# A change to a kernel

A Trainium2 kernel in raw Bass for eight cores. Each change is traced through the code before it is run; then its result is given, and at the end why.

## The inputs

The reference program's inputs, by name, type and shape, before any split over the cores:

~~~text
L0_attn_x: float32 [32, 512, 256]
L0_attn_ln_w: float32 [256]
L0_attn_ln_b: float32 [256]
L0_attn_w_xproj: float32 [256, 192]
L0_attn_w_dt: float32 [64, 256]
L0_attn_b_dt: float32 [256]
L0_attn_A_log: float32 [256, 64]
L0_attn_Dp: float32 [256]
L0_attn_w_out: float32 [256, 256]
L0_ffn_Win: float32 [256, 64]
L0_ffn_bin_: float32 [64]
L0_ffn_W1: float32 [64, 16]
L0_ffn_b1: float32 [64, 16]
L0_ffn_W2: float32 [64, 16]
L0_ffn_b2: float32 [64]
L0_ffn_Wout: float32 [64, 256]
L0_ffn_bout: float32 [256]
~~~

## The kernel

This version passes the check below. Parts that the changes do not touch are left out, as marked.

~~~python
import concourse.bass as bass
from concourse import mybir
from contextlib import ExitStack
F32 = mybir.dt.float32
BF16 = mybir.dt.bfloat16
ALU = mybir.AluOpType
ACT = mybir.ActivationFunctionType
AX = mybir.AxisListType
class Signal:
    def __init__(self, handle, per_tile, tiles):
        self.handle, self.per_tile, self.tiles = handle, per_tile, tiles
class Step:
# ... lines 13 to 15 left out
    def of(self, signal, tile, count=None):
        per = signal.per_tile
        value = min(per * (self.r + tile) + (per if count is None else count), per * signal.tiles)
        return (signal.handle, value) if value > 0 else (self.setup.handle, 1)
def build(nc, x, per_row, x_proj, dt_proj, out_proj, bout, out, NS, M, INNER):
    TOKENS, D = x.shape
    P = 128
    H2 = D // P
    RANK = dt_proj.shape[0] - 1
    SEQ = 512
    TILES = TOKENS // P
    TC = 64
    CHUNKS = TOKENS // TC
    SEQ_TILES = SEQ // P
    G = 4
# ... lines 31 to 37 left out
    NK = INNER // 2
    EPS = 1e-5
    WEIGHT_LOADS = 4
# ... lines 41 to 56 stand in the diff
        def sb(name, shape, dt=F32):
            return ctx.enter_context(nc.sbuf_tensor(name, shape, dt))
        def sig(name, per_tile=1):
            return Signal(ctx.enter_context(nc.semaphore(name)), per_tile, TILES)
        delta_dram = nc.dram_tensor("delta_parts", (TILES, PARTS, P * P), BF16, kind="Internal").ap()
        dx_dram = nc.dram_tensor("dx_parts", (TILES, PARTS, P * P), BF16, kind="Internal").ap()
        b_dram = nc.dram_tensor("b_parts", (TILES, PARTS, P * P), BF16, kind="Internal").ap()
# ... lines 64 to 72 left out
        x_ln = sb("x_ln", [P, D])
        x_hat = sb("x_hat", [P, D])
        xn_t = sb("xn_t", [P, 2, H2, P])
        xd_t = sb("xd_t", [P, RING, H2, P])
        sp_t = sb("sp_t", [P, H2, P])
        sp_ln = sb("sp_ln", [P, H2, P])
        sp_e = sb("sp_e", [P, H2, P])
        sp_u = sb("sp_u", [P, H2, P])
        sp_c = sb("sp_c", [P, H2, P])
        sp_r = sb("sp_r", [P, H2, P])
# ... lines 83 to 88 stand in the diff
        z_t = sb("z_t", [P, H2, P])
# ... lines 90 to 108 stand in the diff
        def parts_of(packed, shapes):
            views, at = [], 0
# ... lines 111 to 116 left out
        A_log_sb, by_half, by_pair, b1w2, b2_bin = parts_of(
            per_row_sb, ((H2, NS), (3, H2), (3, NK), (2, INNER), (1, 2)))
        x_proj_sb = sb("x_proj_sb", list(x_proj.shape))
# ... lines 120 to 126 stand in the diff
        input_ps = ps("input_ps", [P, 1024])
        y_ps = ps("y_ps", [P, 512])
        tr_ps = ps("tr_ps", [P, 512])
        proj_ps = ps("proj_ps", [P, 512])
        post_ps = ps("post_ps", [P, 512])
        (per_row_loaded, weights_loaded, ident_zeroed, ident_made, rows_zeroed, a_rows_zeroed, c_zeroed,
         setup_dve, setup_act, setup_done, a_split, a_written, a_loaded, ffn_setup, ffn_biased, diag_made,
# ... lines 134 to 149 left out
        b_written = sig("b_written", 64)
        delta_written = sig("delta_written", 32)
        dx_written = sig("dx_written", 64)
        delta_loaded = [sig(f"delta_loaded{h}", 128) for h in range(2)]
        rows_loaded = [sig(f"rows_loaded{k}", 128) for k in range(2)]
# ... lines 155 to 183 stand in the diff
        hidden_made = sig("hidden_made", NK)
        g_summed = sig("g_summed")
        g_made = sig("g_made")
        f_summed = sig("f_summed")
        out_made = sig("out_made")
        out_stored = sig("out_stored", 16)
        def is_tile(j):
            return 0 <= j < TILES
# ... lines 192 to 215 left out
        def x1_of(st, tile):
            return x1 if st.r + tile < TILES - 1 else x_in
        def run_finish(finish, st, slot):
# ... lines 219 to 221 left out
            for s in LAST_TILE.get(slot, ()) if st.r == TILES else ():
                finish(Step(TILES + 1), s)
        def run_steps(step):
            for i in range(-LEAD, TILES + LAG):
                step(Step(i))
        def every_part_thrice(dram):
            return dram.unsqueeze(1).broadcast_to([PARTS, 3, dram.shape[1]])
        def all_parts_thrice(dram):
# ... lines 230 to 239 stand in the diff
            eng.wait_ge(*st.of(softplus_steps, OLD, 1))
            eng.tensor_tensor(sp_c[:, :, :], sp_c[:, :, :], sp_r[:, :, :], ALU.mult).then_inc(softplus_steps.handle, 1)
            eng.wait_ge(*st.of(softplus_steps, OLD, 2))
            eng.tensor_tensor(sp_c[:, :, :], sp_ln[:, :, :], sp_c[:, :, :], ALU.subtract)\
               .then_inc(softplus_steps.handle, 1)
# ... lines 245 to 271 stand in the diff
        def _(sp):
            sp.dma_start(x_in[:, :], x[0:P, :]).then_inc(x_loaded.handle, 16)
# ... lines 274 to 280 stand in the diff
                for h in range(H2):
                    sp.dma_start(a_dram[:, 3 * h:3 * h + 3, :].rearrange("o a (p c) -> p (o a) c", c=P),
                                 b_parts[:, :, h, :]).then_inc(a_written.handle, 16)
                sp.wait_ge(a_written.handle, 16 * H2)
                sp.wait_ge(a_rows_zeroed.handle, 1)
                for g in range(G):
                    sp.dma_start(a_rows[32 * g:32 * g + TERMS, :, :].rearrange("p q c -> p (q c)"),
                                 all_parts_thrice(a_dram[0, :, g * QD * P:(g + 1) * QD * P])
                                 ).then_inc(a_loaded.handle, 16)
            def load_delta(st, k, half):
                if not is_chunk(2 * st.r + k):
                    return
                sp.wait_ge(*st.of(exponent_filled, 0, 8 * (k - 1) + 4 * (half + 1)))
# ... lines 294 to 298 left out
            def load_b(st, k):
                if not is_chunk(2 * st.r + 2 + k):
                    return
                sp.wait_ge(*st.of(b_written, 1))
                sp.wait_ge(*st.of(input_filled, 0, 8 * k + 8))
# ... lines 304 to 308 left out
            def load_dx(st, k):
                if not is_chunk(2 * st.r + 2 + k):
                    return
                sp.wait_ge(*st.of(dx_written, 1))
                sp.wait_ge(*st.of(input_filled, 0, 8 * k + 8))
                for g in range(G):
                    lo = (2 * g + k) * QT * P
                    sp.dma_start(dx_rows[32 * g:32 * g + TERMS, k, g, :, :].rearrange("p q c -> p (q c)"),
# ... lines 317 to 336 stand in the diff
                                 ).then_inc(dx_written.handle, 16)
            def load_x(tile):
                sp.dma_start(x_in[:, :], x[tile * P:(tile + 1) * P, :]).then_inc(x_loaded.handle, 16)
            def step(st):
# ... lines 341 to 343 left out
                if first:
                    sp.wait_ge(rows_zeroed.handle, 1)
# ... lines 346 to 348 left out
                if first:
                    sp.wait_ge(*st.of(delta_written, 1))
                    for half in range(2):
# ... lines 352 to 358 stand in the diff
                    write_b(Step(-2))
                if is_tile(r - 1):
                    sp.wait_ge(*st.of(x1_steps, -2, 1))
                    sp.dma_start(x_res[:, :], x[(r - 1) * P:r * P, :]).then_inc(res_loaded.handle, 16)
                load_b(st, 1)
                load_dx(st, 1)
                if is_tile(r - 2):
                    sp.wait_ge(*st.of(out_made, -2))
                    sp.dma_start(out[(r - 2) * P:(r - 1) * P, :], y_out[:, :]).then_inc(out_stored.handle, 16)
                if not first:
                    sp.wait_ge(*st.of(delta_written, 1))
# ... lines 370 to 385 left out
        def _(pe):
            mm = pe.matmul
            pe.wait_ge(setup_done.handle, 1)
            pe.wait_ge(weights_loaded.handle, 16 * WEIGHT_LOADS)
            def exponent(st, k, s):
# ... lines 391 to 397 left out
                for q in range(4 * s, 4 * s + 4):
                    last = mm(exponent_of(st, k, s)[:, (q % 4) * G * TC:(q % 4 + 1) * G * TC], a_rows[:, q, :],
                              delta_rows[:, s // 4, :, q % (QD // 2), :], start=True, stop=True)
                last.then_inc(exponent_filled.handle, 1)
            def scan_input(st, k, s):
# ... lines 403 to 407 left out
                for n in range(2):
                    q = 2 * s + n
                    last = mm(filled[:, n * 512:(n + 1) * 512], b_rows[:, kn, q, :],
                              dx_rows[:, kn, :, q, :], start=True, stop=True)
                last.then_inc(input_filled.handle, 1)
            def last_y_sum(st, part):
# ... lines 414 to 418 left out
                for q in range(QT):
                    for g in range(G):
                        t = QT * g + q
                        last = mm(input_ps[32 * g:32 * g + 32, ch], c_cols[:, 1, t, :], state[:, 1, ch, 1 + G * q + g],
                                  start=(q == 0), stop=(q == QT - 1))
                if part == LAST_Y_PARTS - 1:
                    last.then_inc(y_summed.handle, 1)
            def turn_y(st, k):
                pe.wait_ge(*st.of(y_copied, 0, k - 1))
# ... lines 428 to 433 stand in the diff
                kp = (k + 1) % 2
                if s == 0:
                    pe.wait_ge(*st.of(c_placed, 0, 2 * k))
                    pe.wait_ge(*st.of(y_copied, 0, k - 1))
                    pe.wait_ge(*st.of(scanned, 0, 8 * k))
                for n in range(2):
                    for g in range(G):
                        t = QT * g + 2 * s + n
                        last = mm(y_ps[32 * g:32 * g + 32, 0:P], c_cols[:, kp, t, :], state[:, kp, :, 1 + G * (2 * s + n) + g],
                                  start=(s == 0 and n == 0), stop=(s == UNITS - 1 and n == 1))
                if s == UNITS - 1:
                    last.then_inc(y_summed.handle, 1)
            def step(st):
                r = st.r
                if r == 0:
                    pe.wait_ge(a_loaded.handle, 16 * G)
                if r == LAG:
                    pe.wait_ge(ffn_ready.handle, 1)
                for k in range(2):
                    for s in range(UNITS):
# ... lines 454 to 467 left out
                            scan_input(st, 1, unit)
                        prepare(st, UNITS * k + s)
# ... lines 470 to 477 stand in the diff
                        pe.transpose(tr_ps[:, h * P:(h + 1) * P], x_ln[:, h * P:(h + 1) * P], ident[:, :])
                    for h in range(H2):
                        last = pe.transpose(tr_ps[:, (2 + h) * P:(3 + h) * P], x_hat[:, h * P:(h + 1) * P],
                                            ident[:, :])
# ... lines 482 to 502 stand in the diff
                    last.then_inc(projected.handle, 1)
                if slot == SUM_DT and is_tile(r + LEAD):
                    pe.wait_ge(*st.of(proj_copied, LEAD, 1))
                    pe.wait_ge(*st.of(z_made, 0, 0))
                    for h in range(H2):
# ... lines 508 to 527 stand in the diff
                for h in range(H2):
                    if slot == mix_slot(st, h) and is_tile(r - 1):
                        pe.wait_ge(*st.of(z_made, -1))
                        if r < TILES:
# ... lines 532 to 534 left out
                        last = mm(post_of(st, -1)[:, 0:D], z_t[:, h, :], wout_sb[:, h, :],
                                  start=(h == 0), stop=(h == H2 - 1))
                        if h == H2 - 1:
                            last.then_inc(mixed.handle, 1)
                if not is_tile(r - 2):
                    return
                post = post_of(st, -2)
                if slot == TURN_X1:
                    pe.wait_ge(*st.of(x1_normed, -2))
                    for h in range(H2):
                        last = pe.transpose(post[:, h * P:(h + 1) * P], x1_ln[:, h * P:(h + 1) * P], ident[:, :])
                    last.then_inc(x1_turned.handle, 1)
                if slot == SUM_S:
                    pe.wait_ge(*st.of(x1_copied, -2))
                    for h in range(H2):
                        last = mm(post[:, 0:P], win_sb[:, h, :], x1_t[:, h, :], start=(h == 0), stop=(h == H2 - 1))
                    last.then_inc(s_summed.handle, 1)
                if slot in SUM_G:
                    part = NK // len(SUM_G)
                    at = SUM_G.index(slot) * part
                    pe.wait_ge(*st.of(hidden_made, -2))
                    for n in range(at, at + part):
                        half = n % 2
                        last = mm(post[half * M:(half + 1) * M, 2 * P:3 * P], w2_diag[:, n, :], hidden[:, n, :],
                                  start=(n < 2), stop=(n >= NK - 2))
                    if slot == SUM_G[-1]:
# ... lines 561 to 569 stand in the diff
            act.preload_act_table_set("natural_log_exp_and_others")
            act.wait_ge(per_row_loaded.handle, 16)
            act.activation(sp_e[:, :, 0:NS], A_log_sb, ACT.Exp).then_inc(setup_act.handle, 1)
            act.wait_ge(setup_done.handle, 1)
            def place_input(st, k, s, filled):
# ... lines 575 to 577 left out
                act.activation(state[:, (k + 1) % 2, :, 1 + 2 * G * s:1 + 2 * G * (s + 1)],
                               filled[:, :].rearrange("p (t d) -> p d t", t=2 * G),
                               ACT.Copy).then_inc(input_placed.handle, 1)
            def step(st):
                r = st.r
                for k in range(2):
                    for s in range(UNITS):
# ... lines 585 to 593 left out
                        slot = UNITS * k + s
                        for unit in first_units(st, slot):
# ... lines 596 to 602 stand in the diff
                        if slot == EXP_T and is_tile(r + LEAD - 1):
                            act.wait_ge(*st.of(t_taken, LEAD - 1))
                            act.wait_ge(*st.of(dx_turned, LEAD - 2))
                            act.activation(sp_e[:, :, :], sp_ln[:, :, :], ACT.Exp, scale=-1.0)\
# ... lines 607 to 647 stand in the diff
            def feed_forward(st, slot):
                if not is_tile(st.r - 2):
                    return
                post = post_of(st, -2)
                if slot == COPY_X1:
                    act.wait_ge(*st.of(x1_turned, -2))
                    act.activation(x1_t[:, :, :], post[:, 0:D].rearrange("p (h t) -> p h t", h=H2), ACT.Copy)\
# ... lines 655 to 664 left out
                act.wait_ge(*st.of(s_summed, -2))
                act.wait_ge(*st.of(g_summed, -3))
                for n in range(at, at + part):
                    act.activation(hidden[:, n, :], post[:, 0:P], ACT.Relu, bias=hidden_bias[:, n:n + 1],
                                   scale=by_pair[:, 0, n:n + 1]).then_inc(hidden_made.handle, 1)
            run_steps(step)
        @block.vector
        def _(dve):
            def made(signal):
                count = [0]
                def then(op):
                    count[0] += 1
                    op.then_inc(signal.handle, 1)
                    dve.wait_ge(signal.handle, count[0])
                return then
            then = made(setup_dve)
# ... lines 681 to 692 stand in the diff
                then(dve.tensor_scalar(rest, rest, -1.0, None, ALU.mult))
                for a in range(3):
                    for h in range(H2):
                        part = b_parts[:, a, h, h * NS:(h + 1) * NS]
                        then(dve.tensor_copy(part, sp_e[:, h, 0:NS]))
                        if a < 2:
                            then(dve.tensor_tensor(sp_e[:, h, 0:NS], sp_e[:, h, 0:NS], part, ALU.subtract))
                dve.engine_nop().then_inc(a_split.handle, 1)
            def ffn_constants():
# ... lines 702 to 705 left out
                dve.engine_nop().then_inc(ffn_biased.handle, 1)
# ... lines 707 to 732 left out
            def copy_y(st, k):
# ... lines 734 to 736 left out
                dve.tensor_copy(y_tok[:, :].rearrange("p (g q) -> p g q", g=G),
                                sums[:, 0:P].rearrange("p (q g) -> p g q", g=G)).then_inc(y_copied.handle, 1)
            def make_z(st, k):
                dve.wait_ge(*st.of(y_turned, 0, k - 1))
                dve.wait_ge(*st.of(mixed, -2))
                tokens = slice(k * TC, (k + 1) * TC)
                dve.tensor_tensor(z_t[:, :, tokens].rearrange("p h (q g) -> p h q g", g=G),
                                  tr_ps[:, 0:P].rearrange("p (g q h) -> p h q g", g=G, h=H2),
                                  xd_t[:, (st.r - 1) % RING, :, tokens].rearrange("p h (q g) -> p h q g", g=G),
                                  ALU.add).then_inc(z_made.handle, 1)
            def place_c(st, k):
# ... lines 748 to 750 left out
                dve.wait_ge(*st.of(proj_copied, 0))
                for h in range(H2):
                    rows = slice(h * NS, (h + 1) * NS)
                    dst = c_cols[rows, k, :, :].rearrange("p (g q) c -> p g (q c)", g=G)
                    dve.tensor_copy(dst[:, :, h:h + 34 * (QT - 1) + 1:34],
                                    c_t[rows, st.r % C_RING, k * TC:(k + 1) * TC]
                                    .rearrange("p (q g) -> p g q", g=G)).then_inc(c_placed.handle, 1)
            def prepare(st, slot):
# ... lines 759 to 770 stand in the diff
                    dve.wait_ge(*st.of(x_loaded, LEAD))
                    dve.bn_stats(stats[:, 0, :], x_in[:, :]).then_inc(stats_made.handle, 1)
                    dve.wait_ge(*st.of(stats_made, LEAD, 1))
                    dve.bn_aggr(moments[:, 0, :], stats[:, 0, :]).then_inc(stats_made.handle, 1)
                    dve.wait_ge(*st.of(stats_made, LEAD, 2))
                    dve.tensor_scalar(rstd[:, 0, 0:1], moments[:, 0, 1:2], EPS, None, ALU.add)\
                       .then_inc(stats_made.handle, 1)
                    dve.wait_ge(*st.of(stats_made, LEAD, 3))
                    dve.reciprocal(x_rec[:, :], rstd[:, 0, 0:1]).then_inc(stats_made.handle, 1)
                    dve.wait_ge(*st.of(stats_made, LEAD, 4))
                    dve.tensor_scalar(rstd[:, 0, 1:2], x_rec[:, :], moments[:, 0, 1:2], EPS, ALU.mult, ALU.add)\
                       .then_inc(stats_made.handle, 1)
# ... lines 783 to 803 stand in the diff
                    dve.wait_ge(*st.of(mixed, -1))
                    dve.wait_ge(*st.of(res_loaded, -1))
                    dve.tensor_tensor(x1_of(st, -1)[:, :], post_of(st, -1)[:, 0:D], x_res[:, :], ALU.add)\
                       .then_inc(x1_steps.handle, 1)
                    dve.wait_ge(*st.of(x1_steps, -1, 1))
                    dve.bn_stats(stats[:, 2, :], x1_of(st, -1)[:, :]).then_inc(x1_steps.handle, 1)
                    dve.wait_ge(*st.of(x1_steps, -1, 2))
                    dve.bn_aggr(moments[:, 2, :], stats[:, 2, :]).then_inc(x1_steps.handle, 1)
                    dve.wait_ge(*st.of(x1_steps, -1, 3))
                    dve.tensor_scalar(rstd[:, 2, 0:1], moments[:, 2, 1:2], EPS, None, ALU.add)\
                       .then_inc(x1_steps.handle, 1)
# ... lines 815 to 827 stand in the diff
        @block.gpsimd
        def _(pool):
            pool.memset(ident[:, :], 0.0).then_inc(ident_zeroed.handle, 1)
            pool.wait_ge(ident_zeroed.handle, 1)
            pool.affine_select(out=ident[:, :], in_=ident[:, :], compare_op=ALU.not_equal, fill=1.0, base=0,
# ... lines 833 to 837 left out
            pool.wait_ge(setup_done.handle, 1)
            def carry(st, k, half):
                c = 2 * st.r + k
                if not (is_chunk(c) and is_chunk(c + 1)):
                    return
                ch = slice(64 * half, 64 * (half + 1))
                pool.wait_ge(*st.of(scanned, 0, 8 * k + 4 * (half + 1)))
                dst = state[:, (k + 1) % 2, ch, 0]
                if k == 1 and st.r % SEQ_TILES == SEQ_TILES - 1:
                    pool.memset(dst, 0.0).then_inc(carried.handle, 1)
                else:
                    pool.tensor_copy(dst, state[:, k, ch, W - 1]).then_inc(carried.handle, 1)
            def w2_diagonals():
                last = w2_diag[:, NK - 1, :]
                pool.tensor_tensor(last, ident[:, 0:M], ident[:, M:2 * M], ALU.add).then_inc(diag_made.handle, 1)
# ... lines 853 to 856 left out
            def zero_rows():
                for z in (delta_rows[:, :, :, :, :].rearrange("p k g q t -> p (k g q t)").bitcast(F32),
                          dx_rows[:, :, :, :, :].rearrange("p k g q c -> p (k g q c)").bitcast(F32)):
                    last = pool.memset(z, 0.0)
                last.then_inc(rows_zeroed.handle, 1)
            def step(st):
                r = st.r
                new = is_tile(r + LEAD)
# ... lines 865 to 872 stand in the diff
                        .then_inc(rstd_made.handle, 1)
                if r == -LEAD:
                    zero_rows()
# ... lines 876 to 886 stand in the diff
           L0_attn_Dp, L0_attn_w_out, L0_ffn_Win, L0_ffn_bin_, L0_ffn_W1, L0_ffn_b1, L0_ffn_W2, L0_ffn_b2,
# ... lines 888 to 899 left out
    (D, NS), (M, INNER), RANK = A_log.shape, W2.shape, np.asarray(L0_attn_w_dt).shape[0]
# ... lines 901 to 933 left out
~~~

## The check

Each version is built for the chip and then run in the instruction-level simulator with its race detector on. The run must end, and the outputs must be finite and agree with the reference within bounds. A version can fail by a data race, a semaphore race, a deadlock, NaN or inf, wrong values, a read of memory that it has not written, or a refusal by the build. The simulator fills memory that was never written with NaN and refuses most reads of bytes that still belong to an earlier tile.

## Change 1, to the kernel above

~~~diff
--- before.py
+++ after.py
@@ -41,16 +41,17 @@
     LEAD, LAG = 3, 2
     RING = 5
     C_RING = 4
-    STATS_X, NORM_X, TURN_LN, SCALE_X = 0, 3, 6, 6
-    PROJECT_DT_B, PROJECT_C, SUM_DT, TAKE_T = 12, 14, 15, 15
+    STATS_X, NORM_X, MAKE_HAT, TURN_X, SCALE_XD, SCALE_XN = 0, 2, 5, 7, 5, 8
+    PROJECT_DT_B, B_REST, B_MIDDLE, B_LAST, PROJECT_C, SUM_DT, TAKE_T = 12, 11, 13, 12, 14, 15, 15
     EXP_T, SUM_U, LN_U, RECIP_U, TURN_DX_FIRST, TURN_DX = 0, 1, 2, 3, 4, 9
+    DX_REST, DX_MIDDLE, DELTA_FIRST, DELTA_MIDDLE = 8, 12, 8, 11
     FIRST_INPUTS = (3, 3, 4, 5, 7, 9, 11, 12)
     Y_TURN, PLACE_C = 2, 3
     MIX, ADD_X = (14, 15), 14
     LAST_Y_PARTS, LAST_Y_SUM = 2, (8, 11)
     LAST_Y, LAST_MIX, LAST_TILE = 4, 6, {7: (0, 1), 8: (2, 3), 10: (4, 5)}
-    NORM_X1, TURN_X1, COPY_X1, SUM_S, HIDDEN = 0, 3, 3, 4, (4, 5, 6, 7)
-    SUM_G, BIAS_G, SUM_F, ADD_X1 = (8, 9), 9, 10, 10
+    TURN_X1, COPY_X1, SUM_S, HIDDEN = 4, 4, 5, (5, 6, 7, 8)
+    SUM_G, BIAS_G, SUM_F, ADD_X1 = (9, 10), 10, 12, 11
     assert H2 * NS == P and H2 * M == P and UC * TC == 1024
     ctx = ExitStack()
     with ctx:
@@ -83,6 +84,8 @@
         delta_parts = sb("delta_parts_sb", [P, 3, H2, P], BF16)
         dx_parts = sb("dx_parts_sb", [P, H2, 3, P], BF16)
         b_parts = sb("b_parts_sb", [P, 3, H2, P], BF16)
+        dx_tok = sb("dx_tok", [P, H2, P])
+        b_tok = sb("b_tok", [P, NS])
         c_t = sb("c_t", [P, C_RING, P])
         dtr_t = sb("dtr_t", [RANK + 1, P])
         y_tok = sb("y_tok", [P, P])
@@ -90,19 +93,16 @@
         x_res = sb("x_res", [P, D])
         x1 = sb("x1", [P, D])
         x1_ln = sb("x1_ln", [P, D])
-        x1_t = sb("x1_t", [P, H2, P])
+        x1_t = x1_ln[:, :].rearrange("p (h t) -> p h t", h=H2)
         hidden = sb("hidden", [P, NK, P])
         g_t = sb("g_t", [P, P])
         y_out = sb("y_out", [P, D])
         stats = sb("stats", [P, 3, 6])
         moments = sb("moments", [P, 3, 2])
         rstd = sb("rstd", [P, 3, 2])
-        x_rec = sb("x_rec", [P, 1])
         wdt_sb = sb("wdt_sb", [RANK + 1, D])
-        bout_sb = sb("bout_sb", [1, D])
-        ones_row = sb("ones_row", [1, P])
+        bout_sb = sb("bout_sb", [P, D])
         ident = sb("ident", [P, P])
-        minus_ident = sb("minus_ident", [P, P], BF16)
         w2_diag = sb("w2_diag", [P, NK, M])
         g_bias = sb("g_bias", [P, 1])
         hidden_bias = sb("hidden_bias", [P, NK])
@@ -120,7 +120,9 @@
         wx_sb, wc_sb = parts_of(x_proj_sb, ((H2, RANK + NS), (H2, P)))
         out_proj_sb = sb("out_proj_sb", list(out_proj.shape))
         wout_sb, win_sb, fout_sb = parts_of(out_proj_sb, ((H2, D), (H2, P), (1, D)))
+        x_rec = sb("x_rec", [P, 1])
         minus_half = sb("minus_half", [P, 2])
+        minus_one = sb("minus_one", [P, 1])
         def ps(name, shape):
             return ctx.enter_context(nc.psum_tensor(name, shape, F32))
         exponent_ps = ps("exponent_ps", [P, 1024])
@@ -155,29 +157,34 @@
         x_loaded = sig("x_loaded", 16)
         stats_made = sig("stats_made", 5)
         rstd_made = sig("rstd_made")
-        normed = sig("normed", 2)
+        normed = sig("normed")
+        hat_made = sig("hat_made")
         x_turned = sig("x_turned")
-        xn_made = sig("xn_made", 4)
+        xd_made = sig("xd_made", 2)
+        xn_made = sig("xn_made", 2)
         projected = sig("projected", 2)
         proj_copied = sig("proj_copied", 2)
         dt_summed = sig("dt_summed")
         t_taken = sig("t_taken", 2)
         e_made = sig("e_made")
-        u_made = sig("u_made")
+        u_made = sig("u_made", 2)
         ln_made = sig("ln_made")
         r_made = sig("r_made")
         softplus_steps = sig("softplus_steps", 5)
-        delta_split = sig("delta_split", 4)
+        delta_cast = sig("delta_cast", 2)
+        delta_rest = sig("delta_rest", 2)
         dx_turned = sig("dx_turned")
-        dx_split = sig("dx_split", 3)
-        dx_rest = sig("dx_rest", 2)
-        b_split = sig("b_split", 3)
-        b_rest = sig("b_rest", 2)
+        dx_cast = sig("dx_cast", 2)
+        dx_rest = sig("dx_rest")
+        dx_last = sig("dx_last")
+        b_cast = sig("b_cast", 2)
+        b_rest = sig("b_rest")
+        b_last = sig("b_last")
         res_loaded = sig("res_loaded", 16)
         mixed = sig("mixed")
         x1_steps = sig("x1_steps", 4)
-        x1_rstd = sig("x1_rstd")
-        x1_normed = sig("x1_normed")
+        x1_normed = sig("x1_normed", 2)
+        x1_biased = sig("x1_biased")
         x1_turned = sig("x1_turned")
         x1_copied = sig("x1_copied")
         s_summed = sig("s_summed")
@@ -230,10 +237,14 @@
             return dram.unsqueeze(0).broadcast_to([3, PARTS, dram.shape[1]])
         def token_group(dram, g):
             return dram[:, g * 2 * QT * P:(g + 1) * 2 * QT * P].rearrange("r (q c) -> q r c", c=P)
+        def normalise(eng, st, n, src, dst, signal, tile):
+            eng.wait_ge(*st.of(signal, tile, 1))
+            eng.tensor_scalar(dst[:, :], src[:, :], moments[:, n, 0:1], rstd[:, n, 1:2],
+                              ALU.subtract, ALU.mult).then_inc(signal.handle, 1)
         OLD = LEAD - 1
         def softplus_rest_of_u(eng, st):
             eng.wait_ge(*st.of(u_made, OLD))
-            eng.scalar_tensor_tensor(sp_c[:, :, :], sp_u[:, :, :], 1.0, sp_e[:, :, :], ALU.subtract, ALU.subtract)\
+            eng.tensor_tensor(sp_c[:, :, :], sp_c[:, :, :], sp_e[:, :, :], ALU.subtract)\
                .then_inc(softplus_steps.handle, 1)
         def softplus_sum(eng, st):
             eng.wait_ge(*st.of(r_made, OLD))
@@ -245,27 +256,35 @@
             eng.wait_ge(*st.of(softplus_steps, OLD, 3))
             eng.tensor_tensor(sp_t[:, :, :], sp_t[:, :, :], sp_c[:, :, :], ALU.add).then_inc(softplus_steps.handle, 1)
             eng.wait_ge(*st.of(softplus_steps, OLD, 4))
-            eng.tensor_tensor(sp_e[:, :, :], sp_t[:, :, :], xn_t[:, (st.r + OLD) % 2, :, :], ALU.mult).then_inc(softplus_steps.handle, 1)
-        def split(eng, st, rest, parts, signal):
-            eng.tensor_copy(parts[0], rest).then_inc(signal.handle, 1)
-            eng.wait_ge(*st.of(signal, OLD, 1))
-            eng.tensor_tensor(rest, rest, parts[0], ALU.subtract).then_inc(signal.handle, 1)
-            eng.wait_ge(*st.of(signal, OLD, 2))
-            eng.tensor_copy(parts[1], rest).then_inc(signal.handle, 1)
-            eng.wait_ge(*st.of(signal, OLD, 3))
-            eng.tensor_tensor(parts[2], rest, parts[1], ALU.subtract).then_inc(signal.handle, 1)
-        def split_delta(eng, st):
+            eng.tensor_tensor(sp_e[:, :, :], sp_t[:, :, :], xn_t[:, (st.r + OLD) % 2, :, :], ALU.mult)\
+               .then_inc(softplus_steps.handle, 1)
+        def delta_without_first(eng, st):
+            eng.wait_ge(*st.of(delta_cast, OLD, 1))
             eng.wait_ge(*st.of(softplus_steps, OLD))
-            eng.wait_ge(*st.of(delta_written, OLD - 1))
-            split(eng, st, sp_t[:, :, :], [delta_parts[:, a, :, :] for a in range(3)], delta_split)
+            eng.tensor_tensor(sp_t[:, :, :], sp_t[:, :, :], delta_parts[:, 0, :, :], ALU.subtract)\
+               .then_inc(delta_rest.handle, 1)
+        def delta_without_middle(eng, st):
+            eng.wait_ge(*st.of(delta_cast, OLD, 2))
+            eng.wait_ge(*st.of(delta_rest, OLD, 1))
+            eng.tensor_tensor(delta_parts[:, 2, :, :], sp_t[:, :, :], delta_parts[:, 1, :, :], ALU.subtract)\
+               .then_inc(delta_rest.handle, 1)
+        def dx_without_middle(eng, st):
+            eng.wait_ge(*st.of(dx_cast, OLD, 2))
+            eng.wait_ge(*st.of(dx_rest, OLD))
+            eng.tensor_tensor(dx_parts[:, :, 2, :], dx_tok[:, :, :], dx_parts[:, :, 1, :], ALU.subtract)\
+               .then_inc(dx_last.handle, 1)
+        def first_of_all(st):
+            return st.r + OLD == 0
         def dx_slot(st):
-            return TURN_DX_FIRST if st.r + OLD == 0 else TURN_DX
-        def dx_in_psum(h=None):
-            if h is None:
-                return proj_ps[:, 0:D].rearrange("p (h g q) -> p h q g", h=H2, g=G)
-            return proj_ps[:, h * P:(h + 1) * P]
+            return TURN_DX_FIRST if first_of_all(st) else TURN_DX
+        def dx_in_psum():
+            return proj_ps[:, 0:D].rearrange("p (h g q) -> p h q g", h=H2, g=G)
+        def by_row_groups(tokens):
+            return tokens.rearrange("p h (q g) -> p h q g", g=G)
         def b_in_psum():
             return proj_ps[:, P:P + NS]
+        def both_blocks(a):
+            return b_parts[:, a, :, :].rearrange("p h (b c) -> p (h b) c", c=NS)[:, 0:2 * H2:3, :]
         Step.setup = setup_done
         block = ctx.enter_context(nc.Block())
         @block.sync
@@ -274,7 +293,7 @@
             sp.dma_start(per_row_sb[:, :], per_row).then_inc(per_row_loaded.handle, 16)
             loads = [sp.dma_start(dst, src).then_inc(weights_loaded.handle, 16) for dst, src in (
                 (x_proj_sb[:, :], x_proj), (wdt_sb[:, :], dt_proj), (out_proj_sb[:, :], out_proj),
-                (bout_sb[:, :], bout))]
+                (bout_sb[:, :], bout.to_broadcast([P, D])))]
             assert len(loads) == WEIGHT_LOADS
             def load_a():
                 sp.wait_ge(a_split.handle, 1)
@@ -317,20 +336,20 @@
                                  all_parts_thrice(dx_dram[st.r + 1, :, lo:lo + QT * P])
                                  ).then_inc(rows_loaded[k].handle, 16)
             def write_b(st):
-                sp.wait_ge(*st.of(b_split, 2))
+                sp.wait_ge(*st.of(b_last, 2))
                 for g in range(G):
                     sp.dma_start(token_group(b_dram[st.r + 2], g),
                                  b_parts[g:P:G, :, :, :].rearrange("p a h c -> p (a h) c")
                                  ).then_inc(b_written.handle, 16)
             def write_delta(st):
-                sp.wait_ge(*st.of(delta_split, 2))
+                sp.wait_ge(*st.of(delta_rest, 2))
                 for k in range(2):
                     sp.dma_start(
                         delta_dram[st.r + 2, :, k * P * TC:(k + 1) * P * TC].rearrange("r (p t) -> p r t", t=TC),
                         delta_parts[:, :, :, k * TC:(k + 1) * TC].rearrange("p a h t -> p (a h) t")
                     ).then_inc(delta_written.handle, 16)
             def write_dx(st):
-                sp.wait_ge(*st.of(dx_split, 2))
+                sp.wait_ge(*st.of(dx_last, 2))
                 for g in range(G):
                     sp.dma_start(token_group(dx_dram[st.r + 2], g),
                                  dx_parts[g:P:G, :, :, :].rearrange("p h a c -> p (h a) c")
@@ -352,7 +371,7 @@
                         load_delta(Step(0), 0, half)
                 load_delta(st, 1, 1)
                 if is_tile(r + LEAD + 1):
-                    sp.wait_ge(*st.of(normed, LEAD, 1))
+                    sp.wait_ge(*st.of(normed, LEAD))
                     load_x(r + LEAD + 1)
                 if r == -LEAD:
                     load_a()
@@ -428,6 +447,7 @@
                 if k == 0:
                     pe.wait_ge(*st.of(t_taken, LEAD - 1))
                 else:
+                    pe.wait_ge(*st.of(xd_made, LEAD))
                     pe.wait_ge(*st.of(xn_made, LEAD))
                 pe.transpose(tr_ps[:, 0:P], y_tok[:, :], ident[:, :]).then_inc(y_turned.handle, 1)
             def y_sum(st, k, s):
@@ -470,8 +490,9 @@
                         run_finish(finish, st, UNITS * k + s)
             def prepare(st, slot):
                 r = st.r
-                if slot == TURN_LN and is_tile(r + LEAD):
+                if slot == TURN_X and is_tile(r + LEAD):
                     pe.wait_ge(*st.of(normed, LEAD))
+                    pe.wait_ge(*st.of(hat_made, LEAD))
                     pe.wait_ge(*st.of(z_made, 0, -1))
                     pe.wait_ge(*st.of(t_taken, LEAD - 1))
                     for h in range(H2):
@@ -482,21 +503,17 @@
                     last.then_inc(x_turned.handle, 1)
                 if slot == PROJECT_DT_B and is_tile(r + LEAD):
                     pe.wait_ge(*st.of(xn_made, LEAD))
-                    pe.wait_ge(*st.of(dx_split, LEAD - 1))
+                    pe.wait_ge(*st.of(dx_rest, LEAD - 1))
                     for h in range(H2):
                         last = mm(proj_ps[0:RANK, 0:P], wx_sb[:, h, 0:RANK], xn_t[:, (r + LEAD) % 2, h, :],
                                   start=(h == 0), stop=(h == H2 - 1))
                     for h in range(H2):
-                        last = mm(proj_ps[:, P:P + NS], xn_t[:, (r + LEAD) % 2, h, :], wx_sb[:, h, RANK:RANK + NS],
+                        last = mm(b_in_psum(), xn_t[:, (r + LEAD) % 2, h, :], wx_sb[:, h, RANK:RANK + NS],
                                   start=(h == 0), stop=(h == H2 - 1))
                     last.then_inc(projected.handle, 1)
-                for a in range(2):
-                    if slot == PROJECT_DT_B + 1 + a and is_tile(r + LEAD):
-                        pe.wait_ge(*st.of(b_split, LEAD, a + 1))
-                        mm(b_in_psum(), minus_ident[:, :], b_parts[:, a, 0, 0:NS], start=False, stop=True,
-                           skip_group_check=True)\
-                            .then_inc(b_rest.handle, 1)
                 if slot == PROJECT_C and is_tile(r + LEAD):
+                    pe.wait_ge(*st.of(b_rest, LEAD))
+                    pe.wait_ge(*st.of(proj_copied, LEAD, 1))
                     for h in range(H2):
                         last = mm(proj_ps[:, 2 * P:3 * P], wc_sb[:, h, :], xn_t[:, (r + LEAD) % 2, h, :],
                                   start=(h == 0), stop=(h == H2 - 1))
@@ -508,20 +525,11 @@
                         last = mm(tr_ps[:, h * P:(h + 1) * P], wdt_sb[:, h * P:(h + 1) * P], dtr_t[:, :],
                                   start=True, stop=True)
                     last.then_inc(dt_summed.handle, 1)
-                for a in range(2):
-                    if is_tile(r + OLD) and slot == dx_slot(st) + 1 + a:
-                        pe.wait_ge(*st.of(dx_split, OLD, a + 1))
-                        for h in range(H2):
-                            last = mm(dx_in_psum(h), minus_ident[:, :],
-                                      dx_parts[:, h, a, :].rearrange("p (q g) -> p g q", g=G), start=False,
-                                      stop=True, skip_group_check=True)
-                        last.then_inc(dx_rest.handle, 1)
                 if is_tile(r + OLD) and slot == dx_slot(st):
                     pe.wait_ge(*st.of(softplus_steps, LEAD - 1))
                     pe.wait_ge(*st.of(proj_copied, LEAD - 1))
                     for h in range(H2):
-                        last = mm(dx_in_psum(h), sp_e[:, h, :], ident[:, :], start=(h == 0), stop=True, is_transpose=True,
-                                  skip_group_check=True)
+                        last = pe.transpose(proj_ps[:, h * P:(h + 1) * P], sp_e[:, h, :], ident[:, :])
                     last.then_inc(dx_turned.handle, 1)
             def finish(st, slot):
                 r = st.r
@@ -561,9 +569,7 @@
                         last.then_inc(g_summed.handle, 1)
                 if slot == SUM_F:
                     pe.wait_ge(*st.of(g_made, -2))
-                    mm(post[:, 0:D], g_t[:, :], fout_sb[:, 0, :], start=True, stop=False)
-                    mm(post[:, 0:D], ones_row[:, :], bout_sb[:, :], start=False, stop=True)\
-                        .then_inc(f_summed.handle, 1)
+                    mm(post[:, 0:D], g_t[:, :], fout_sb[:, 0, :], start=True, stop=True).then_inc(f_summed.handle, 1)
             run_steps(step)
         @block.scalar
         def _(act):
@@ -596,7 +602,7 @@
                             place_input(st, 1, unit, first_input_ps(unit))
                         if slot == TAKE_T and is_tile(r + LEAD):
                             act.wait_ge(*st.of(dt_summed, LEAD))
-                            act.wait_ge(*st.of(delta_split, LEAD - 1))
+                            act.wait_ge(*st.of(delta_rest, LEAD - 1))
                             for to, f in ((sp_ln, ACT.Abs), (sp_t, ACT.Relu)):
                                 act.activation(to[:, :, :], tr_ps[:, 0:D].rearrange("p (h t) -> p h t", h=H2), f)\
                                    .then_inc(t_taken.handle, 1)
@@ -607,41 +613,64 @@
                                .then_inc(e_made.handle, 1)
                         if slot == SUM_U and is_tile(r + LEAD - 1):
                             act.wait_ge(*st.of(e_made, LEAD - 1))
-                            act.activation(sp_u[:, :, :], sp_e[:, :, :], ACT.Identity, bias=1.0).then_inc(u_made.handle, 1)
+                            act.activation(sp_u[:, :, :], sp_e[:, :, :], ACT.Identity, bias=1.0)\
+                               .then_inc(u_made.handle, 1)
+                            act.wait_ge(*st.of(u_made, LEAD - 1, 1))
+                            act.activation(sp_c[:, :, :], sp_u[:, :, :], ACT.Identity, bias=minus_one[:, :])\
+                               .then_inc(u_made.handle, 1)
                         if slot == LN_U and is_tile(r + LEAD - 1):
-                            act.wait_ge(*st.of(u_made, LEAD - 1))
+                            act.wait_ge(*st.of(u_made, LEAD - 1, 1))
                             act.activation(sp_ln[:, :, :], sp_u[:, :, :], ACT.Ln).then_inc(ln_made.handle, 1)
                         if slot == RECIP_U and is_tile(r + LEAD - 1):
                             act.wait_ge(*st.of(ln_made, LEAD - 1))
                             act.activation(sp_r[:, :, :], sp_ln[:, :, :], ACT.Exp, scale=-1.0)\
                                .then_inc(r_made.handle, 1)
-                        split_parts(st, slot)
+                        prepare(st, slot)
                         run_finish(feed_forward, st, slot)
-            def split_parts(st, slot):
-                for a in range(3):
-                    if is_tile(st.r + OLD) and slot == dx_slot(st) + a:
-                        if a == 0:
-                            act.wait_ge(*st.of(dx_turned, OLD))
-                            act.wait_ge(*st.of(dx_written, OLD - 1))
-                        else:
-                            act.wait_ge(*st.of(dx_rest, OLD, a))
-                        act.activation(dx_parts[:, :, a, :].rearrange("p h (q g) -> p h q g", g=G), dx_in_psum(),
-                                       ACT.Copy).then_inc(dx_split.handle, 1)
-                    if is_tile(st.r + LEAD) and slot == PROJECT_DT_B + a:
-                        if a == 0:
-                            act.wait_ge(*st.of(projected, LEAD, 1))
-                            act.activation(dtr_t[0:RANK, :], proj_ps[0:RANK, 0:P], ACT.Copy)\
-                               .then_inc(proj_copied.handle, 1)
-                            act.wait_ge(*st.of(b_written, LEAD - 1))
-                            act.wait_ge(a_written.handle, 16 * H2)
-                        else:
-                            act.wait_ge(*st.of(b_rest, LEAD, a))
-                        if a == 2:
-                            act.wait_ge(*st.of(projected, LEAD))
-                        blocks = b_parts[:, a, :, :].rearrange("p h (b c) -> p (h b) c", c=NS)
-                        act.activation(blocks[:, 0:2 * H2:3, :], b_in_psum().unsqueeze(1).broadcast_to([P, H2, NS]),
-                                       ACT.Copy).then_inc(b_split.handle, 1)
-                if is_tile(st.r + LEAD) and slot == PROJECT_C:
+            def prepare(st, slot):
+                if is_tile(st.r + OLD):
+                    if slot == (dx_slot(st) + 1 if first_of_all(st) else DELTA_FIRST):
+                        act.wait_ge(*st.of(softplus_steps, OLD, 4))
+                        act.wait_ge(*st.of(delta_written, OLD - 1))
+                        act.activation(delta_parts[:, 0, :, :], sp_t[:, :, :], ACT.Copy).then_inc(delta_cast.handle, 1)
+                    if slot == (dx_slot(st) + 2 if first_of_all(st) else DELTA_MIDDLE):
+                        act.wait_ge(*st.of(delta_rest, OLD, 1))
+                        act.activation(delta_parts[:, 1, :, :], sp_t[:, :, :], ACT.Copy).then_inc(delta_cast.handle, 1)
+                    if slot == dx_slot(st):
+                        act.wait_ge(*st.of(dx_turned, OLD))
+                        act.wait_ge(*st.of(dx_written, OLD - 1))
+                        act.activation(by_row_groups(dx_parts[:, :, 0, :]), dx_in_psum(), ACT.Copy)\
+                           .then_inc(dx_cast.handle, 1)
+                    if slot == (dx_slot(st) + 1 if first_of_all(st) else DX_MIDDLE):
+                        act.wait_ge(*st.of(dx_rest, OLD))
+                        act.activation(dx_parts[:, :, 1, :], dx_tok[:, :, :], ACT.Copy).then_inc(dx_cast.handle, 1)
+                if not is_tile(st.r + LEAD):
+                    return
+                if slot == MAKE_HAT:
+                    act.wait_ge(*st.of(normed, LEAD))
+                    act.wait_ge(*st.of(x_turned, LEAD - 1))
+                    act.activation(x_hat[:, :], x_ln[:, :], ACT.Copy, scale=rstd[:, 1, 1:2])\
+                       .then_inc(hat_made.handle, 1)
+                if slot == SCALE_XN:
+                    act.wait_ge(*st.of(x_turned, LEAD))
+                    act.wait_ge(*st.of(softplus_steps, LEAD - 2))
+                    for h in range(H2):
+                        act.activation(xn_t[:, (st.r + LEAD) % 2, h, :], tr_ps[:, (2 + h) * P:(3 + h) * P],
+                                       ACT.Identity, bias=by_half[:, 1, h:h + 1], scale=by_half[:, 0, h:h + 1])\
+                           .then_inc(xn_made.handle, 1)
+                if slot == PROJECT_DT_B:
+                    act.wait_ge(*st.of(projected, LEAD, 1))
+                    act.activation(dtr_t[0:RANK, :], proj_ps[0:RANK, 0:P], ACT.Copy).then_inc(proj_copied.handle, 1)
+                    act.wait_ge(*st.of(b_written, LEAD - 1))
+                    act.wait_ge(a_written.handle, 16 * H2)
+                    act.activation(both_blocks(0), b_in_psum().unsqueeze(1).broadcast_to([P, H2, NS]), ACT.Copy)\
+                       .then_inc(b_cast.handle, 1)
+                if slot == B_MIDDLE:
+                    act.wait_ge(*st.of(b_rest, LEAD))
+                    act.activation(both_blocks(1), b_tok[:, :].unsqueeze(1).broadcast_to([P, H2, NS]), ACT.Copy)\
+                       .then_inc(b_cast.handle, 1)
+                if slot == PROJECT_C:
+                    act.wait_ge(*st.of(projected, LEAD))
                     act.wait_ge(*st.of(c_placed, LEAD - C_RING))
                     act.activation(c_t[:, (st.r + LEAD) % C_RING, :], proj_ps[:, 2 * P:3 * P], ACT.Copy)\
                        .then_inc(proj_copied.handle, 1)
@@ -681,12 +710,12 @@
             dve.memset(b_parts[:, :, :, :].rearrange("p a h c -> p (a h c)").bitcast(F32), 0.0)
             dve.memset(dtr_t[RANK:RANK + 1, :], 1.0)
             dve.memset(g_bias[M:P, :], 0.0)
-            dve.memset(ones_row[:, :], 1.0)
+            dve.memset(minus_one[:, :], -1.0)
             then(dve.memset(minus_half[:, :], -0.5))
             dve.memset(a_rows[:, :, :].rearrange("p q c -> p (q c)").bitcast(F32), 0.0)\
                .then_inc(a_rows_zeroed.handle, 1)
             dve.wait_ge(ident_made.handle, 1)
-            dve.tensor_scalar(minus_ident[:, :], ident[:, :], -1.0, None, ALU.mult).then_inc(setup_done.handle, 1)
+            dve.engine_nop().then_inc(setup_done.handle, 1)
             def split_a():
                 dve.wait_ge(setup_act.handle, 1)
                 rest = sp_e[:, :, 0:NS]
@@ -759,12 +788,20 @@
                 r = st.r
                 if r == -LEAD and slot == NORM_X + 1:
                     split_a()
-                if is_tile(r + OLD) and slot == SUM_U + 1:
-                    softplus_rest_of_u(dve, st)
-                if is_tile(r + OLD) and slot == (RECIP_U if r < 0 else RECIP_U + 1):
-                    softplus_sum(dve, st)
-                if r + OLD == 0 and slot == TURN_DX_FIRST + 1:
-                    split_delta(dve, st)
+                if r < 0 and is_tile(r + OLD):
+                    if slot == LN_U:
+                        softplus_rest_of_u(dve, st)
+                    if slot == RECIP_U:
+                        softplus_sum(dve, st)
+                if is_tile(r + OLD) and slot == (dx_slot(st) + 1 if first_of_all(st) else DX_REST):
+                    dve.wait_ge(*st.of(dx_cast, OLD, 1))
+                    dve.wait_ge(*st.of(dx_last, OLD - 1))
+                    dve.tensor_tensor(by_row_groups(dx_tok[:, :, :]), dx_in_psum(), by_row_groups(dx_parts[:, :, 0, :]),
+                                      ALU.subtract).then_inc(dx_rest.handle, 1)
+                    if first_of_all(st):
+                        delta_without_first(dve, st)
+                        dx_without_middle(dve, st)
+                        delta_without_middle(dve, st)
                 if not is_tile(r + LEAD):
                     return
                 if slot == STATS_X:
@@ -783,21 +820,24 @@
                 if slot == NORM_X:
                     dve.wait_ge(*st.of(rstd_made, LEAD))
                     dve.wait_ge(*st.of(x_turned, LEAD - 1))
+                    dve.wait_ge(*st.of(hat_made, LEAD - 1))
                     dve.tensor_scalar(x_ln[:, :], x_in[:, :], moments[:, 0, 0:1], rstd[:, 1, 0:1],
                                       ALU.subtract, ALU.mult).then_inc(normed.handle, 1)
-                    dve.wait_ge(*st.of(normed, LEAD, 1))
-                    dve.tensor_scalar(x_hat[:, :], x_ln[:, :], rstd[:, 1, 1:2], None, ALU.mult)\
-                       .then_inc(normed.handle, 1)
-                if slot == SCALE_X:
+                if slot == (SCALE_XD if r >= 0 else SCALE_XN):
                     dve.wait_ge(*st.of(x_turned, LEAD))
-                    dve.wait_ge(*st.of(softplus_steps, LEAD - 2))
                     for h in range(H2):
                         dve.tensor_scalar(xd_t[:, (r + LEAD) % RING, h, :], tr_ps[:, h * P:(h + 1) * P],
-                                          by_half[:, 2, h:h + 1], None, ALU.mult).then_inc(xn_made.handle, 1)
-                    for h in range(H2):
-                        dve.tensor_scalar(xn_t[:, (r + LEAD) % 2, h, :], tr_ps[:, (2 + h) * P:(3 + h) * P],
-                                          by_half[:, 0, h:h + 1], by_half[:, 1, h:h + 1],
-                                          ALU.mult, ALU.add).then_inc(xn_made.handle, 1)
+                                          by_half[:, 2, h:h + 1], None, ALU.mult).then_inc(xd_made.handle, 1)
+                if slot == (B_REST if r >= 0 else PROJECT_DT_B):
+                    dve.wait_ge(*st.of(b_cast, LEAD, 1))
+                    dve.wait_ge(*st.of(b_last, LEAD - 1))
+                    dve.tensor_tensor(b_tok[:, :], b_in_psum(), b_parts[:, 0, 0, 0:NS], ALU.subtract)\
+                       .then_inc(b_rest.handle, 1)
+                if slot == (B_LAST if r >= 0 else B_MIDDLE):
+                    dve.wait_ge(*st.of(b_cast, LEAD))
+                    dve.wait_ge(*st.of(b_rest, LEAD))
+                    dve.tensor_tensor(both_blocks(2), b_tok[:, :].unsqueeze(1).broadcast_to([P, H2, NS]),
+                                      both_blocks(1), ALU.subtract).then_inc(b_last.handle, 1)
             def finish(st, slot):
                 r = st.r
                 if slot == add_x_slot(st) and is_tile(r - 1):
@@ -815,13 +855,11 @@
                 if not is_tile(r - 2):
                     return
                 post, x1_tile = post_of(st, -2), x1_of(st, -2)
-                if slot == NORM_X1:
-                    dve.wait_ge(*st.of(x1_rstd, -2))
-                    dve.wait_ge(*st.of(x1_turned, -3))
-                    dve.tensor_scalar(x1_ln[:, :], x1_tile[:, :], moments[:, 2, 0:1], rstd[:, 2, 1:2],
-                                      ALU.subtract, ALU.mult).then_inc(x1_normed.handle, 1)
+                if slot == 0 and r >= TILES:
+                    normalise(dve, st, 2, x1_tile, x1_ln, x1_normed, -2)
                 if slot == ADD_X1:
                     dve.wait_ge(*st.of(f_summed, -2))
+                    dve.wait_ge(*st.of(x1_biased, -2))
                     dve.wait_ge(*st.of(out_stored, -3))
                     dve.tensor_tensor(y_out[:, :], post[:, 0:D], x1_tile[:, :], ALU.add).then_inc(out_made.handle, 1)
             run_steps(step)
@@ -865,8 +903,11 @@
                 old = is_tile(r + LEAD - 1) and r + LEAD - 1 > 0
                 if is_tile(r - 2):
                     pool.wait_ge(*st.of(x1_steps, -2))
+                    pool.wait_ge(*st.of(s_summed, -3))
                     pool.tensor_tensor(rstd[:, 2, 1:2], rstd[:, 2, 0:1], minus_half[:, 0:1], ALU.pow)\
-                        .then_inc(x1_rstd.handle, 1)
+                        .then_inc(x1_normed.handle, 1)
+                    if r < TILES:
+                        normalise(pool, st, 2, x1, x1_ln, x1_normed, -2)
                 if new:
                     pool.wait_ge(*st.of(stats_made, LEAD))
                     pool.tensor_tensor(rstd[:, 1, :], rstd[:, 0, :], minus_half[:, :], ALU.pow)\
@@ -876,11 +917,23 @@
                 if r == -LEAD + 1:
                     pool.memset(c_cols[:, :, :, :], 0.0).then_inc(c_zeroed.handle, 1)
                     w2_diagonals()
+                if old and r >= 0:
+                    softplus_rest_of_u(pool, st)
+                    softplus_sum(pool, st)
                 carry(st, 0, 0)
+                carry(st, 0, 1)
                 if old:
-                    split_delta(pool, st)
-                carry(st, 0, 1)
+                    delta_without_first(pool, st)
+                if is_tile(r - 2):
+                    pool.wait_ge(*st.of(x1_normed, -2))
+                    x1_tile = x1_of(st, -2)
+                    pool.tensor_tensor(x1_tile[:, :], x1_tile[:, :], bout_sb[:, :], ALU.add)\
+                        .then_inc(x1_biased.handle, 1)
+                if old:
+                    delta_without_middle(pool, st)
                 carry(st, 1, 0)
+                if old:
+                    dx_without_middle(pool, st)
                 carry(st, 1, 1)
             run_steps(step)
 def kernel(L0_attn_x, L0_attn_ln_w, L0_attn_ln_b, L0_attn_w_xproj, L0_attn_w_dt, L0_attn_b_dt, L0_attn_A_log,
~~~

### Trace

1. Hunks in order.
 - Slot constants move; MAKE_HAT, TURN_X, SCALE_XD/XN, B_*, DX_* and DELTA_* are new.
 - `dx_tok`, `b_tok` and `minus_one` are added. `x1_t` becomes a view of `x1_ln`, `bout_sb` is [P, D], and `ones_row` and `minus_ident` go.
 - Signals are split: `normed`/`hat_made`, `xd_made`/`xn_made`, `delta_cast`/`delta_rest`, `dx_cast`/`dx_rest`/`dx_last`, `b_cast`/`b_rest`/`b_last`, `x1_normed` 2, `x1_biased`, `u_made` 2.
 - Helpers are shared by DVE and Pool.
 - SP waits and the `bout` broadcast load change.
 - PE loses the minus-identity matmuls and the bias matmul, and its waits change.
 - ACT gains the hat, xn, delta casts and u-1.
 - DVE gains the rests; Pool gains softplus, the x1 normalise, the x1 bias and dx's last part.

2. Space. Added per partition: 1024 + 256 + 4. Removed: 1024 (`x1_t`), 512, 256. `bout_sb` keeps its 1024 bytes per partition. The total falls.

3. Setup. `minus_one` is set before `then(dve.memset(minus_half...))`, which is waited. `engine_nop` then increments `setup_done` after `dve.wait_ge(ident_made.handle, 1)`. ACT waits for `setup_done` before using the bias. The VectorE queue is strict FIFO in the Trainium skill's PSUM page, and an engine nop reaches the engine. Closed.

4. Does the alias `x1_t`/`x1_ln` clobber? PE transposes `x1_ln`; ACT waits `x1_turned` and only then overwrites it through `x1_t`; PE reads it for `s_summed`. The next `x1_ln` write follows Pool's `s_summed, -3` wait, directly or, for r >= TILES on DVE, through `x1_normed` count 1, which Pool raised after that wait. Closed.

5. `x1_normed` has two increments: Pool's pow, then the normalise. At r = TILES DVE makes the second. Pool's pow for tile TILES-1 waits for `s_summed` of TILES-2, which lies behind that tile's full `x1_normed`, so no other increment can meet a wait. `moments[:, 2]` and `x1` are rewritten by DVE at slot 14; DVE at slot 11 waited `x1_biased`, which Pool raises after the normalise. On the last tiles DVE itself normalises at slot 0. The last tile pulls slots 0 to 5 into r = TILES; DVE's slot-7 normalise needs Pool's pow of step TILES + 1, which needs PE's slot-5 `s_summed`, DVE's own slot-6 `x1_steps` and Pool's earlier steps.

6. Softplus. r = -2 and -1 run on DVE (tiles 0, 1), r >= 0 on Pool (tiles 2 on). ACT's new write of `sp_c` could meet the previous tile's read. EXP_T on ACT waited `dx_turned, LEAD - 2`, and PE made that after the full `softplus_steps` of that tile. Closed. The arithmetic is still (u - 1) - e. Pool's two-tensor and tensor-scalar operands are all SBUF, as it has no PSUM access.

7. Delta. Cast 0 waits step count 4 (`sp_t` final) and `delta_written`; the subtraction writing `sp_t` waits count 5 and cast 1; cast 1's second part waits `delta_rest` 1. TAKE_T waits `delta_rest` in full before rewriting `sp_t`. The SP store waits `delta_rest` 2 per tile, which implies both casts.

8. dx and B. DVE reads `proj_ps` for `dx_rest` only after `dx_cast` 1, so ACT's read is over; PE's PROJECT_DT_B waits `dx_rest`. DVE's `b_rest` waits `b_cast` 1, and PROJECT_C waits `b_rest` and `proj_copied` 1 before writing that bank. ACT's C copy waits full `projected`. `both_blocks` with 2 x 2 blocks of NS = 64 and step 3 picks blocks 0 and 3, the same two as before. `dx_tok` and `b_tok` are written before use, and reuse waits `dx_last` and `b_last`.

9. x path. `x_hat` on ACT reads `rstd[:, 1, 1:2]`. Does Pool overwrite it at the next step? Pool waits `stats_made`, which DVE issues after the previous step's `x_turned` wait, and PE raised that after `hat_made`. Closed. NORM_X waits `hat_made` for `x_ln`. At r < 0 SUM_DT overwrites `tr_ps` columns that DVE reads for xd, with no `xd_made` wait. PE's PROJECT_C at slot 14 waits `b_rest`, issued on DVE after the xd operations; DVE is FIFO. Closed.

10. `tr_ps` is one bank: 512 fp32. After `x_turned`, ACT reads columns 2P to 4P and DVE reads 0 to 2P, and nothing orders the two reads. The Trainium skill's PSUM page says that ACT and DVE reads of one bank and quadrant collide on silicon, reads included. Both accesses are reads of disjoint columns with no writer between them: TURN_X came before, and turn_y waits both `xd_made` and `xn_made`. By memory contents nothing can differ; whether the check counts such a read pair is not shown. This stays an open risk.

11. Deadlock. At r = -2: PE dx at slot 4, ACT dx cast at 4, ACT delta cast at 5, DVE rest at 5, ACT dx middle at 5, DVE's dx part, ACT delta middle at 6, DVE's last delta. No cycle. At r = -1 DVE slot 8 waits ACT's slot-9 dx cast; PE slots 7 to 9 need `normed`, `hat_made` and `softplus_steps`, all earlier, and ACT's slot-8 xn does not need xd. At r >= 0 DVE slot 5 waits PE slot 7, slot 8 waits ACT 9, slot 11 waits PE 12, and slot 12 waits ACT 13. These need the other queues to run ahead of DVE by one or two units. PE's slot-9 `scanned` wait needs units 0 to 7, which DVE should have scanned by slot 8. The buffer waits of the exponent units and the place of `copy_y` within the slot are left out, so the lead is not proved. The separate r < 0 slots match the absence of scans there.

12. Values. The output bias moved from a rank-1 matmul to `x1_tile + bout_sb` after the normalise has read x1, and `ADD_X1` waits `x1_biased`. For the last tile `x1_of` is `x_in`, whose loads are over. xn keeps scale `by_half[:, 0]` and bias `by_half[:, 1]`. The sums agree.

13. Weighing. No printed line shows a missing write-against-read order or an unordered increment. The riskiest new access is ACT's and DVE's shared read of `tr_ps`; its writers are closed by PE's waits on `xd_made`, `xn_made` and `b_rest`, but the bank conflict between the two reads remains the main way to fail. The slot shifts on DVE come next. The forecast is a pass.

Verdict before the run: it passes the check (chance of passing: 64 in 100).

### Result

The version failed with a data race.

~~~text
PsumBankConflict: PSUM bank conflict (core 0): DVE READ(tr_ps) and the earlier Activation READ(tr_ps) both use PSUM bank 5, partitions 0-31, and nothing orders them: the earlier instruction is Activation instruction #4 and engine DVE is only synchronized with Activation instructions through #2.
Prior Instruction I-6386 : ACT Activation out=[dt.float32@xn_t_set+128:[[512, 128], [1, 128]]] in=[dt.float32@tr_ps_set+384:[[512, 128], [1, 128]], dt.float32@per_row_sb_set+131:[[192, 128], [1, 1]], dt.float32@per_row_sb_set+129:[[192, 128], [1, 1]], 0] func=ActivationFunctionType.Identity  update:S[xn_made]++1
Current Instruction I-8798 : DVE TensorScalarPtr wait:S[x_turned]>=1 out=[dt.float32@xd_t_set:[[1280, 128], [1, 128]]] in=[dt.float32@tr_ps_set:[[512, 128], [1, 128]], dt.float32@per_row_sb_set+132:[[192, 128], [1, 1]]] op0=AluOpType.mult reverse0=False op1=AluOpType.bypass reverse1=False apply_transpose=False is_tensor_scalar_addr=False is_scalar_tensor_tensor=False is_tensor_tensor_scan=False negate_second_output=False  update:S[xd_made]++1
~~~

## Trying a fix

Step 10 found this: ACT's `xn_t` read at columns 384 and on, and DVE's `xd_t` read at column 0, share `tr_ps`, bank 5, with only `x_turned` before both. They need an order: DVE first for r >= 0; ACT first for r < 0, where `DX_REST` precedes xd.

~~~diff
--- before.py
+++ after.py
@@ -654,4 +654,6 @@
                 if slot == SCALE_XN:
                     act.wait_ge(*st.of(x_turned, LEAD))
+                    if st.r >= 0:
+                        act.wait_ge(*st.of(xd_made, LEAD))
                     act.wait_ge(*st.of(softplus_steps, LEAD - 2))
                     for h in range(H2):
@@ -826,4 +828,6 @@
                 if slot == (SCALE_XD if r >= 0 else SCALE_XN):
                     dve.wait_ge(*st.of(x_turned, LEAD))
+                    if r < 0:
+                        dve.wait_ge(*st.of(xn_made, LEAD))
                     for h in range(H2):
                         dve.tensor_scalar(xd_t[:, (r + LEAD) % RING, h, :], tr_ps[:, h * P:(h + 1) * P],
~~~

Each full count of 2 covers both reads of the first reader. At r = -1 DVE already waits for ACT's slot-9 `dx_cast`, so waiting for slot-8 xn closes no cycle. At r >= 0 ACT's slot 8 needs DVE's slot 5, which needs PE's slot 7. No tensor or semaphore is added. The left-out slot order and a second fault that the first one hid are the remaining risks; a pass is more likely than not. Chance of passing: 77 in 100.

The patched version passed the check.

The run confirms that the two added waits close the reported pair and leave no other fault for this check; the patched version was not run on a chip. The patch cures the fault: each second reader waits for the first reader's full count of 2. It gives up the overlap of ACT's and DVE's reads of `tr_ps`; both engines keep their work. The reported DVE read waits for `x_turned` >= 1, so it belongs to tile 0 at r = -3, where the new DVE wait orders it; the new ACT wait orders the same pair for r >= 0. The run tested both hunks together, so neither is proven alone.

## Why change 1 failed

The deciding rule is the Trainium skill's PSUM page, and the check enforces it: two engines on one bank and quadrant must be ordered, reads against reads included. Before the change one queue protected these lines: DVE made both halves under `SCALE_X`. A chip would be harmed if the accesses overlap: the page measured such a pair raising `PSUM_COLLISION`, with wrong data. This kernel on a chip: not run.

The trace in hindsight. Step 10 found the exact pair, said that "nothing orders the two reads", and cited the page's rule. It then fell back on "By memory contents nothing can differ" and left the finding as "an open risk". The contents are not what the rule protects. The words "nothing orders the two reads" are also too wide for r = -1: there DVE's slot 8 waits for ACT's slot-9 dx cast, which follows ACT's xn reads, before it makes xd. At r = -3, where the message lies, no such wait exists. The check's printed text does not name bank conflicts, so the doubt whether it counts such pairs was fair; but an unordered pair that the page lists as colliding was reason to forecast a failure.

Step 13 repeats the error: "No printed line shows a missing write-against-read order" limits the search to writes, and PE's later waits on `xd_made` and `xn_made` order only the next writers after the reads.

Step 9 holds. Step 11's doubt about DVE's lead was no fault: the patched version keeps all the slots and passed. Its remark that at r = -1 ACT's slot-8 xn does not need xd also holds, and matters to the repair: DVE's slot 8 waits there for ACT's slot-9 dx cast before it makes xd, so an ACT wait for `xd_made` in that step would close a cycle.

To carry over. When a change moves an access of a PSUM tile to another engine, find the tile's bank and quadrants and require an order, by a direct wait or through a chain of waits, against every other engine's accesses there, even if both only read disjoint columns. A shared wait on the producer and a later wait by the next writer do not order them.
